# A change to a kernel

A Trainium2 kernel in raw Bass. Each change is traced through the code before it is run; then its result is given, and at the end why.

## The inputs

From the reference program:

~~~python
kernel_name = 'mk_adj_preln_d1_adj_256_ce24c2'
_drawn_inputs = setup_inputs
def setup_inputs(seed: int = 0):
    np.random.seed(seed)
    _w = jnp.asarray
    def _rec_inputs():
        import jax
        import jax.numpy as jnp
        _gk = jax.random.key(seed)
        x = -0.000929 + 1 * jax.random.normal(jax.random.fold_in(_gk, 1), (8192, 256), jnp.float32)
        _a = jax.random.bernoulli(jax.random.fold_in(_gk, 2), 0.000488281, (8192, 8192))
        adj = _a.astype(jnp.int32)
        return x, adj
    x, adj = _rec_inputs()
    def _L0_gnn_setup():
        import jax, jax.numpy as jnp
        import numpy as np
        N, IN_F, H, D = (4096, 256, 4, 64)
        NEG_SLOPE = 0.2
        key = jax.random.key(seed)
        ks = jax.random.split(key, 8)
        s_w = 1.0 / np.sqrt(H * D)
        s_u = 1.0
        return {'inputs': jax.random.normal(ks[0], (N, IN_F), jnp.float32), 'adj_mat': jax.random.randint(ks[1], (N, N), 0, 2, jnp.int32), 'weight': jax.random.normal(ks[2], (IN_F, H * D), jnp.float32) * s_w, 'weight_u': jax.random.normal(ks[3], (H, D, 1), jnp.float32) * s_u, 'weight_v': jax.random.normal(ks[4], (H, D, 1), jnp.float32) * s_u, 'bias': jax.random.normal(ks[5], (1, H * D), jnp.float32) * s_w, 'proj_w': jax.random.normal(ks[6], (H * D, IN_F), jnp.float32) * (1.0 / np.sqrt(IN_F)), 'proj_b': jax.random.normal(ks[7], (H * D,), jnp.float32) * (1.0 / np.sqrt(IN_F))}
    _L0_gnn_all = _L0_gnn_setup()
    _L0_gnn_in = {k: v for k, v in _L0_gnn_all.items() if k in ('weight', 'weight_u', 'weight_v', 'bias', 'proj_w', 'proj_b', )}
    del _L0_gnn_all
    return {
        "x": x,
        "adj": adj,
        "L0_gnn_weight": _L0_gnn_in["weight"],
        "L0_gnn_weight_u": _L0_gnn_in["weight_u"],
        "L0_gnn_weight_v": _L0_gnn_in["weight_v"],
        "L0_gnn_bias": _L0_gnn_in["bias"],
        "L0_gnn_proj_w": _L0_gnn_in["proj_w"],
        "L0_gnn_proj_b": _L0_gnn_in["proj_b"],
    }
def setup_inputs(seed=0):
    import zlib
    import numpy as np
    out = dict(_drawn_inputs(seed))
    spreads = {}
    factors = {}
    for name, (base, spread) in spreads.items():
        noise = np.random.default_rng([zlib.crc32(name.encode()), seed]).standard_normal(out[name].shape)
        drawn = base * np.exp(spread * noise) if base else spread * noise
        out[name] = jnp.asarray(drawn.astype(out[name].dtype))
    for name, factor in factors.items():
        out[name] = (out[name] * factor).astype(out[name].dtype)
    return out
~~~

## The kernel

This version passes the check below. Parts that the changes do not touch are left out, as marked.

~~~python
from contextlib import ExitStack
import concourse.bass as bass
from concourse import mybir
ALU = mybir.AluOpType
ACT = mybir.ActivationFunctionType
F32 = mybir.dt.float32
BF16 = mybir.dt.bfloat16
I32 = mybir.dt.int32
U32 = mybir.dt.uint32
AX_X = mybir.AxisListType.X
P = 128
SLOTS = 16
OWN = 5
SPILL = SLOTS - OWN
BLOCKS = OWN + 1
BITS = 8
LOAD = 4
UNITS = 2
HELD = 4
GS = 2
RING = 3
FIRST = 16
LAST = 16383
NEG = -1e30
SLOPE = 0.2
EPS = 1e-5
class Steps:
    def __init__(self, sem):
        self.sem, self.n = sem, 0
    def __call__(self, ins):
        ins.then_inc(self.sem, 1)
        self.n += 1
        return self.n
def gat_kernel(nc, x, adj, weight, weight_u, weight_v, bias, proj_wT, proj_b, out):
    N, D = x.shape
    H, HD = weight_u.shape[0], weight_u.shape[1]
    HF = H * HD
    KC = D // P
    TILES = N // P
    WORDS = N // BITS
    UT = BITS // UNITS
    BANKS = WORDS // 512
    CANDS = 64
    SEG = WORDS // (CANDS // 8)
    ROW = HF + H
    LOADS = TILES // LOAD
    assert 2 * N - 1 == LAST and LOADS == FIRST
    groups = [(t, GS) for t in range(0, TILES, GS)]
    G = len(groups)
    LATE = G - 2
    counts = [2, 1] * (G // 2 - 2) + [2] * 3
    counts += [0] * (G + 2 - len(counts))
    assert sum(counts) == TILES - FIRST and counts[LATE] == GS and counts[LATE + 1] == 0
    picks = [list(range(FIRST + sum(counts[:g]), FIRST + sum(counts[:g + 1]))) for g in range(G + 2)]
    for g in range(1, G - 1):
        assert FIRST + sum(counts[:g]) >= groups[g][0] + groups[g][1]
    AHEAD = [g for g in range(1, LATE) if FIRST + sum(counts[:g - 1]) >= groups[g][0] + GS]
    gathers = [sum(BLOCKS * groups[q][1] for q in range(g % RING, g + 1, RING)) for g in range(G)]
    R_OFF, R_ROW, R_F2, R_F1 = SLOTS, SLOTS + 1, SLOTS + 2, SLOTS + 2 + H
    REC = R_F1 + H
    SENT = R_F1 - OWN
    E_OFF, E_ROW, E_F2 = R_OFF - OWN, R_ROW - OWN, R_F2 - OWN
    with ExitStack() as ctx:
        def sb(name, shape, dt=F32):
            return ctx.enter_context(nc.sbuf_tensor(name, shape, dt))
        def ps(name, shape):
            return ctx.enter_context(nc.psum_tensor(name, shape, F32))
        def sem(name):
            return ctx.enter_context(nc.semaphore(name))
        table = nc.dram_tensor("support_table", (N, ROW), F32, kind="Internal").ap()
        adj_raw = sb("adj_raw", [P, HELD, UT, WORDS], I32)
        base = sb("base", [P, TILES, HF])
# ... lines 73 to 75 left out
        WIDE = RING * GS * BLOCKS * ROW
        att = sb("att", [P, WIDE])
        gathered = att[:, :].rearrange("p (r b k c) -> p r b k c", r=RING, b=GS, k=BLOCKS)
        XN = 2 * LOAD * D
        x_in = att[:, 0:XN].rearrange("p (b i d) -> p b i d", b=2, i=LOAD)
        xhat = att[:, XN:2 * XN].rearrange("p (b i d) -> p b i d", b=2, i=LOAD)
        SN = 2 * 2 * LOAD * ROW
        stage = att[:, 2 * XN:2 * XN + SN].rearrange("p (b h i c) -> p b h i c", b=2, h=2, i=LOAD)
        assert 2 * XN + SN <= WIDE
        uv_tmp = base[:, TILES - 4:].rearrange("p (q c) d -> p q c d", q=2)
        uv_row = base[:, TILES - 6:TILES - 4]
# ... lines 87 to 91 left out
        before = sb("before", [P, P], BF16)
# ... lines 93 to 119 left out
        held = sb("held", [P, GS, SPILL])
        slot_pen = sb("slot_pen", [P, RING, GS, SPILL])
        mid = sb("mid", [P, GS])
        reach = sb("reach", [P, GS])
        distance = sb("distance", [P, GS, P])
        onehot = sb("onehot", [P, 2, GS, P])
        hT = onehot[:].rearrange("p a b m -> p a (b m)")
        onehotT = sb("onehotT", [P, RING, GS, P])
        edge_rec = sb("edge_rec", [P, 2, GS, SENT])
        edge_slot = sb("edge_slot", [P, GS])
        slot_hot = sb("slot_hot", [P, 2, GS, SPILL])
        slot_nbr = sb("slot_nbr", [P, GS, SPILL])
        edge_nbr = sb("edge_nbr", [P, GS])
        idx = sb("idx", [P, RING, GS, BLOCKS], U32)
        score = sb("score", [P, GS, BLOCKS, H])
        void = sb("void", [P, GS, BLOCKS, H])
# ... lines 136 to 156 left out
        def buffer_of(t):
            return 0 if t <= FIRST else (t - FIRST) % 2
# ... lines 159 to 179 left out
        s_idx_own = sem("own_indices_ready")
# ... lines 181 to 188 left out
        s_cleared = sem("ring_slot_cleared")
# ... lines 190 to 250 left out
        POOL_CONSTS = 18
        W_LOADS = 2 * KC + 4
        block = ctx.enter_context(nc.Block())
        @block.sync
        def _(sp):
            def load_x(g):
                if g >= 2:
                    sp.wait_ge(s_xhat, LOAD * (g - 1))
                    sp.wait_ge(s_basev, LOAD * (g - 1))
                sp.dma_start(x_in[:, g % 2].rearrange("p i d -> p (i d)"), x_v[g]).then_inc(s_x_in[g % 2], 16)
            def load_adj(t):
                for u in range(UNITS):
                    n = UNITS * t + u
                    if n >= HELD:
                        sp.wait_ge(s_adj_used, n - HELD + 1)
                    sp.dma_start(adj_raw[:, n % HELD].rearrange("p s e -> p (s e)"),
                                 adj_v[t // LOAD, t % LOAD, u]).then_inc(s_adj_in[n % HELD], 16)
            load_x(0)
            for dst, src in ((uv_row[:, 0, :], weight_u.rearrange("h d o -> o (h d)")),
                             (uv_row[:, 1, :], weight_v.rearrange("h d o -> o (h d)")),
                             (bias_row[:, :], bias),
                             (projb_row, proj_b.rearrange("(o d) -> o d", o=1))):
                sp.dma_start(dst, src.to_broadcast([P, HF])).then_inc(s_w_in, 16)
            for c in range(KC):
                sp.dma_start(w_all[:, c, 0, 0:HF], proj_wT[c * P:(c + 1) * P, :]).then_inc(s_w_in, 16)
                sp.dma_start(w_all[:, c, 1, 0:HF], weight[c * P:(c + 1) * P, :]).then_inc(s_w_in, 16)
            load_adj(0)
            load_x(1)
            load_adj(1)
            for g in range(2, LOADS):
                load_adj(g)
                load_x(g)
            for t in range(LOADS, TILES):
                load_adj(t)
            for g in range(LOADS - 1):
                sp.wait_ge(s_out, LOAD * (g + 1))
                sp.dma_start(out_v[g], base[:, LOAD * g:LOAD * (g + 1)].rearrange("p i d -> p (i d)")).then_inc(s_stored, 16)
            for t in range(TILES - LOAD, TILES):
                sp.wait_ge(s_out, t + 1)
                sp.dma_start(out_rows[t // LOAD, t % LOAD], base[:, t]).then_inc(s_stored, 16)
            sp.wait_ge(s_stored, 16 * (LOADS - 1 + LOAD))
            sp.wait_ge(s_flag, 1)
            with sp.If(sp.value_load(flag[0:1, 0:1], min_val=0, max_val=1) > 0):
                with sp.Fori(0, LOADS) as gi:
                    for qi in range(LOAD):
                        i = LOAD * gi + qi
                        sp.wait_ge(d_init, i + 1)
                        sp.dma_start(dn_x, x_rows[gi, qi]).then_inc(d_x_in, 16)
                        sp.dma_start(dn_adj, adj_rows[gi, qi]).then_inc(d_adj_in, 16)
                        with sp.Fori(0, LOADS) as gc:
                            for qc in range(LOAD):
                                c = LOAD * gc + qc
                                sp.wait_ge(d_acc, TILES * i + c + i + 1)
                                sp.dma_start(dn_sup, table_rows[gc, qc]).then_inc(d_sup_in, 16)
                        sp.wait_ge(d_out, i + 1)
                        sp.dma_start(out_rows[gi, qi], dn_out).then_inc(d_stored, 16)
                sp.wait_ge(d_stored, 16 * TILES)
        @block.tensor
        def _(pe):
            def transposes(t):
                pe.wait_ge(s_xhat, t + 1)
                if t >= 2:
                    pe.wait_ge(s_hT, t - 1)
                for c in range(KC):
                    mm = nc.tensor.transpose(ps_t[t % 2][:, c * P:(c + 1) * P],
                                             xhat[:, t // LOAD % 2, t % LOAD, c * P:(c + 1) * P], ident[:])
                mm.then_inc(s_xT, 1)
            def project(t):
                pe.wait_ge(s_hT, t + 1)
                if t >= 2:
                    pe.wait_ge(s_staged, t - 1)
                for half in range(2):
                    for c in range(KC):
                        mm = nc.tensor.matmul(ps_proj[t % 2][:, half, 0:ROW], hT[:, t % 2, c * P:(c + 1) * P],
                                              w_all[:, c, half, :], start=(c == 0), stop=(c == KC - 1))
                mm.then_inc(s_proj, 1)
            def pack_places(t):
                if buffer_of(t) == 1 and t == FIRST + 1:
                    pe.wait_ge(s_staged, TILES)
                elif t > 0:
                    pe.wait_ge(s_words_seen, t if t <= FIRST else t - 1)
                for k in range(BANKS):
                    nc.tensor.matmul(ps_words[buffer_of(t)][:, k * 512:(k + 1) * 512], ones_row[:],
                                     place[:, k * 512:(k + 1) * 512], start=True, stop=False)
            def pack_unit(t, u):
                n = UNITS * t + u
                pe.wait_ge(s_adj_in[n % HELD], 16 * (n // HELD + 1))
                for s in range(UT):
                    for k in range(BANKS):
                        mm = nc.tensor.matmul(ps_words[buffer_of(t)][:, k * 512:(k + 1) * 512],
                                              pack_w[:, u * UT + s, :], adj_low[:, n % HELD, s, k * 512:(k + 1) * 512],
                                              start=False, stop=(u == UNITS - 1 and s == UT - 1))
                mm.then_inc(s_adj_used, 1)
            pe.wait_ge(s_pool_const, POOL_CONSTS)
            pe.wait_ge(s_dve_const, 9)
            pack_places(0)
            for u in range(UNITS):
                pack_unit(0, u)
            pe.wait_ge(s_w_in, 16 * W_LOADS)
            pe.wait_ge(s_uv, 2 * KC)
            for g in range(LOADS):
                for q in range(LOAD + 1):
# ... lines 353 to 356 left out
                    if q == 1:
                        pack_places(g + 1)
                    if q > 0 and q % (LOAD // UNITS) == 0:
                        pack_unit(g + 1, q // (LOAD // UNITS) - 1)
            def offsets(g):
                first, size = groups[g]
                pe.wait_ge(s_spilled, g + 1)
                if g > 0:
                    pe.wait_ge(s_rec_sb, g)
                nc.tensor.matmul(ps_list[:, 0:size], before[:], spilled[:, first:first + size], start=True, stop=True)
                nc.tensor.matmul(ps_list[:, GS:GS + size], minus_mid[:], spilled[:, first:first + size],
                                 start=True, stop=True).then_inc(s_offset, 1)
            def edge_records(g):
                first, size = groups[g]
                pe.wait_ge(s_onehot, g + 1)
                pe.wait_ge(s_filed, g + 1)
                for b in range(size):
                    mm = nc.tensor.matmul(ps_rec[:, b], onehot[:, g % 2, b], record[:, first + b, OWN:R_F1],
                                          start=True, stop=True)
                mm.then_inc(s_rec, 1)
            def row_scores(g):
                pe.wait_ge(s_score, g + 1)
                for b in range(groups[g][1]):
                    mm = nc.tensor.matmul(ps_row[:, b].rearrange("p k h -> p (k h)"), onehotT[:, g % RING, b],
                                          score_slot[:, b].rearrange("p k h -> p (k h)"), start=True, stop=True)
                mm.then_inc(s_row, 1)
            def edge_refs(g):
                pe.wait_ge(s_ref, g + 1)
                for b in range(groups[g][1]):
                    mm = nc.tensor.matmul(ps_ref[:, b], onehot[:, g % 2, b], row_ref[:, b], start=True, stop=True)
                mm.then_inc(s_refe, 1)
            def aggregate(g, b):
                if g > 0:
                    last, n = groups[g - 1]
                    pe.wait_ge(s_out, last + min(b, n - 1) + 1)
                pe.wait_ge(s_weighted, groups[g][0] + b + 1)
                for k in range(BLOCKS):
                    mm = nc.tensor.matmul(ps_agg[:, b, 0:ROW], ident[:] if k < OWN else onehotT[:, g % RING, b],
                                          gathered[:, g % RING, b, k], start=(k == 0), stop=(k == BLOCKS - 1))
                mm.then_inc(s_agg, 1)
            pe.wait_ge(s_staged, TILES)
            pack_places(FIRST + 1)
            for u in range(UNITS):
                pack_unit(FIRST + 1, u)
            for g in range(LATE):
                if g not in AHEAD:
                    offsets(g)
                if g in AHEAD:
                    edge_records(g)
                if g >= 2:
                    aggregate(g - 2, 0)
                if g not in AHEAD:
                    edge_records(g)
                if g > 0:
                    row_scores(g - 1)
                if g >= 2:
                    aggregate(g - 2, 1)
                if g > 0:
                    edge_refs(g - 1)
                if g + 1 in AHEAD:
                    offsets(g + 1)
                for t in picks[g]:
                    if t + 2 < TILES - 1:
                        pack_places(t + 2)
                        for u in range(UNITS):
                            pack_unit(t + 2, u)
            offsets(LATE)
            pack_places(TILES - 1)
            for u in range(UNITS // 2):
                pack_unit(TILES - 1, u)
            aggregate(LATE - 2, 0)
            edge_records(LATE)
            row_scores(LATE - 1)
            aggregate(LATE - 2, 1)
            for u in range(UNITS // 2, UNITS - 1):
                pack_unit(TILES - 1, u)
            edge_refs(LATE - 1)
            pack_unit(TILES - 1, UNITS - 1)
            offsets(LATE + 1)
            aggregate(LATE - 1, 0)
            edge_records(LATE + 1)
            row_scores(LATE)
            aggregate(LATE - 1, 1)
            edge_refs(LATE)
            aggregate(LATE, 0)
            row_scores(LATE + 1)
            edge_refs(LATE + 1)
            aggregate(LATE, 1)
            aggregate(LATE + 1, 0)
            pe.wait_ge(s_check, 1)
            nc.tensor.matmul(ps_list[0:1, 0:1], missed[:, 2:3], ones_f[:], start=True, stop=True)
            nc.tensor.matmul(ps_list[0:1, 64:64 + TILES], ones_b[:], spilled[:], start=True,
                             stop=True).then_inc(s_missed, 1)
            aggregate(LATE + 1, 1)
            pe.wait_ge(s_flag, 1)
            with pe.If(pe.value_load(flag[0:1, 0:1], min_val=0, max_val=1) > 0):
                def spread_f1(n):
                    pe.wait_ge(d_diag, n + 1)
                    nc.tensor.matmul(ps_f1, dn_ones, dn_diag, start=True, stop=True).then_inc(d_f1, 1)
                with pe.Fori(0, TILES) as i:
                    pe.wait_ge(d_base, 6 * i + 4)
                    for c in range(KC):
                        mm = nc.tensor.transpose(ps_list[:, c * P:(c + 1) * P], dn_xhat[:, c * P:(c + 1) * P], ident[:])
                    mm.then_inc(d_xT, 1)
                    pe.wait_ge(d_hT, i + 1)
                    for c in range(KC):
                        mm = nc.tensor.matmul(ps_agg[:, 1, 0:HF], hT[:, 0, c * P:(c + 1) * P], w_all[:, c, 0, 0:HF],
                                              start=(c == 0), stop=(c == KC - 1))
                    mm.then_inc(d_proj, 1)
# ... lines 466 to 480 left out
        def _(act):
            step = Steps(s_act)
            def deviation(g):
                act.wait_ge(s_stats, g + 1)
                nc.scalar.activation(std[:], mean_var[:, :, 1], ACT.Sqrt, bias=eps_col[:, 0:1]).then_inc(s_std, 1)
            def transposed(t):
                act.wait_ge(s_xT, t + 1)
                if t >= 2:
                    act.wait_ge(s_proj, t - 1)
                nc.scalar.activation(hT[:, t % 2, :], ps_t[t % 2][:, 0:KC * P], ACT.Relu).then_inc(s_hT, 1)
            def staged(t):
                act.wait_ge(s_proj, t + 1)
                nc.scalar.activation(stage[:, t // LOAD % 2, :, t % LOAD, :], ps_proj[t % 2][:, :, 0:ROW],
                                     ACT.Copy).then_inc(s_staged, 1)
            act.wait_ge(s_dve_const, 9)
            deviation(0)
            for g in range(LOADS):
                for q in range(LOAD + 1):
                    if q < LOAD:
                        transposed(LOAD * g + q)
                    if q == 1 and g >= 2:
                        act.wait_ge(s_based, LOAD * (g - 1))
                        act.wait_ge(s_rows_out[g % 2], 16 * (g // 2))
                    if q > 0:
                        staged(LOAD * g + q - 1)
                    if q == 2 and g + 1 < LOADS:
                        deviation(g + 1)
                act.wait_ge(s_staged, LOAD * (g + 1))
                act.dma_start(table_v[g], stage[:, g % 2, 1].rearrange("p i c -> p (i c)")).then_inc(s_rows_out[g % 2], 16)
            def clear(g, at=0, size=GS):
                if g >= RING:
                    act.wait_ge(s_agg, groups[g - RING][0] + at + size)
                nc.scalar.activation(gathered[:, g % RING, at:at + size, :, HF:],
                                     row_no[:, 0:size * BLOCKS * H].rearrange("p (b k h) -> p b k h", b=size, k=BLOCKS),
                                     ACT.Copy, scale=0.0, bias=NEG).then_inc(s_cleared, 1)
            def distances(g):
                first, size = groups[g]
                act.wait_ge(s_spilled, g + 1)
                if g > 0:
                    act.wait_ge(s_onehot, g)
                nc.scalar.activation(reach[:, 0:size], spilled[:, first:first + size], ACT.Square, scale=0.5)
                nc.scalar.activation(slot_pen[:, g % RING, 0:size], held[:, 0:size], ACT.Copy, scale=-NEG,
                                     bias=NEG).then_inc(s_slot_pen, 1)
                act.wait_ge(s_offset, g + 1)
                n = step(nc.scalar.activation(mid[:, 0:size], ps_list[:, GS:GS + size], ACT.Copy))
                nc.scalar.activation(record[:, first:first + size, R_OFF], ps_list[:, 0:size],
                                     ACT.Copy).then_inc(s_filed, 1)
                act.wait_ge(s_act, n)
                for b in range(size):
                    last = nc.scalar.activation(distance[:, b], edge_odd[:], ACT.Square, scale=0.5,
                                                bias=mid[:, b:b + 1])
                last.then_inc(s_distance, 1)
            def record_edges(g):
                size = groups[g][1]
                act.wait_ge(s_rec, g + 1)
                if g >= 2:
                    act.wait_ge(s_score, g - 1)
                nc.scalar.activation(edge_rec[:, g % 2, 0:size], ps_rec[:, 0:size], ACT.Copy).then_inc(s_rec_sb, 1)
            def exponential(g):
                size = groups[g][1]
                act.wait_ge(s_shifted, g + 1)
                for b in range(size):
                    last = nc.scalar.activation(gathered[:, g % RING, b, :, HF:], shifted[:, b], ACT.Exp)
                last.then_inc(s_exp, 1)
            distances(0)
            for g in range(LATE):
                record_edges(g)
                if g == 0:
                    for b in range(2):
                        act.wait_ge(s_rows_out[b], 16 * (LOADS // 2))
                    act.wait_ge(s_xhat, TILES)
                    act.wait_ge(s_xT, TILES)
                    act.wait_ge(s_based, TILES)
                    for q in range(RING):
                        clear(q)
                if g > 0 and g + 1 not in AHEAD:
                    exponential(g - 1)
                if g + 1 >= RING:
                    clear(g + 1)
                distances(g + 1)
                if g > 0 and g + 1 in AHEAD:
                    exponential(g - 1)
            clear(LATE + 1, 0, 1)
            record_edges(LATE)
            exponential(LATE - 1)
            clear(LATE + 1, 1, 1)
            distances(LATE + 1)
            record_edges(LATE + 1)
            exponential(LATE)
            exponential(LATE + 1)
            act.wait_ge(s_flag, 1)
            with act.If(act.value_load(flag[0:1, 0:1], min_val=0, max_val=1) > 0):
                with act.Fori(0, TILES) as i:
                    act.wait_ge(d_base, 6 * i + 2)
                    nc.scalar.activation(std[:, 0:1], mean_var[:, 0, 1:2], ACT.Sqrt,
                                         bias=eps_col[:, 0:1]).then_inc(d_std, 1)
                    act.wait_ge(d_xT, i + 1)
# ... lines 578 to 585 left out
        def _(pool):
# ... lines 587 to 610 left out
            const(pool.tensor_tensor(bias_row[:], bias_row[:], projb_row, ALU.add))
            assert const.n == POOL_CONSTS
            pool.wait_ge(s_pool_const, POOL_CONSTS)
            for t in range(TILES):
                g, q = t // LOAD, t % LOAD
                if q == 0:
                    pool.wait_ge(s_x_in[g % 2], 16 * (g // 2 + 1))
                pool.tensor_tensor(base[:, t], x_in[:, g % 2, q, :], bias_row[:], ALU.add).then_inc(s_basev, 1)
                pool.wait_ge(s_staged, t + 1)
                pool.tensor_copy(record[:, t, R_F2:].rearrange("p (a h) -> p a h", a=2), stage[:, g % 2, :, q, HF:])
                pool.wait_ge(s_basev, t + 1)
                pool.tensor_tensor(base[:, t], base[:, t], stage[:, g % 2, 0, q, 0:HF], ALU.add).then_inc(s_based, 1)
            for b in range(2):
                pool.wait_ge(s_rows_out[b], 16 * (LOADS // 2))
            def gather(g, b, k):
                pool.indirect_dma_start(gathered[:, g % RING, b, k, :], None, table,
                                        bass.IndirectOffsetOnAxis(idx[:, g % RING, b, k:k + 1], 0),
                                        bounds_check=N - 1, oob_is_err=False).then_inc(s_gather[g % RING], 16)
            def gather_own(g):
                pool.wait_ge(s_idx_own, g + 1)
                pool.wait_ge(s_cleared, g + 1)
                for b in range(groups[g][1]):
                    for k in range(OWN):
                        gather(g, b, k)
            def gather_spill(g):
                pool.wait_ge(s_idx_spill, g + 1)
                for b in range(groups[g][1]):
                    gather(g, b, OWN)
            for g in range(G - 1):
                gather_own(g)
                gather_spill(g)
            for b in range(GS):
                pool.wait_ge(s_idx_own, G + b)
                pool.wait_ge(s_cleared, G + b)
                for k in range(OWN):
                    gather(G - 1, b, k)
            gather_spill(G - 1)
        @block.vector
        def _(dve):
            v = nc.vector
            step = Steps(s_dve)
            const = Steps(s_dve_const)
            def after(n):
                dve.wait_ge(s_dve, n)
            const(v.memset(eps_col[:], EPS))
            const(v.memset(ones_f[:], 1.0))
            const(v.memset(ones_b[:], 1.0))
            const(v.memset(ones_row[:], 1.0))
            const(v.memset(bit_one[:], 1))
            const(v.memset(seg_top[:], 0.0))
            dve.wait_ge(s_pool_const, 11)
# ... lines 662 to 679 left out
            const(v.tensor_copy(missed[:, 3:4], ones_f[:]))
            assert const.n == 9
            def pick_words(t, at):
                ps = ps_words[buffer_of(t)]
                dve.wait_ge(s_adj_used, UNITS * (t + 1))
                for s in range(CANDS // 8):
                    last = v.max(cand[:, s * 8:(s + 1) * 8], ps[:, s * SEG:(s + 1) * SEG])
                last.then_inc(s_words_seen, 1)
                dve.wait_ge(s_words_seen, t + 1)
                v.tensor_tensor(seg_top[:], seg_top[:], cand[:, 7::8], ALU.max)
                after(step(v.max(words[:, at, 0:8], cand[:])))
                after(step(v.match_replace(cand_rest[:], words[:, at, 0:8], cand[:], 0.0)))
                return step(v.max(words[:, at, 8:16], cand_rest[:]))
            def split_words(first, size, n):
                k = size * SLOTS
                after(n)
                after(step(v.tensor_copy(words_i[:, 0:k], words[:, 0:size].rearrange("p b k -> p (b k)"))))
                wide = words_i[:, 0:k].unsqueeze(2).to_broadcast([P, k, BITS])
                v.tensor_tensor(marks[:, 0:k], wide, bit_mask[:].unsqueeze(1).to_broadcast([P, k, BITS]),
                                ALU.bitwise_and)
                after(step(v.scalar_tensor_tensor(codes_i[:, 0:k], wide, WORDS - 1,
                                                  bit_code[:].unsqueeze(1).to_broadcast([P, k, BITS]),
                                                  ALU.bitwise_and, ALU.bitwise_xor)))
                after(step(v.scalar_tensor_tensor(codes[:, 0:size].rearrange("p b e -> p (b e)"),
                                                  marks[:, 0:k].rearrange("p k b -> p (k b)"), 0.0,
                                                  codes_i[:, 0:k].rearrange("p k b -> p (k b)"), ALU.is_gt, ALU.mult)))
                for b in range(size):
                    t = first + b
                    after(step(v.max(record[:, t, 0:8], codes[:, b])))
                    after(step(v.match_replace(codes_rest[:], record[:, t, 0:8], codes[:, b], 0.0)))
                    n = step(v.max(record[:, t, 8:16], codes_rest[:]))
                return n
            for g in range(LOADS):
                dve.wait_ge(s_x_in[g % 2], 16 * (g // 2 + 1))
# ... lines 714 to 729 left out
                picked = split_words(g, 1, pick_words(g, 0))
            def list_own(g, at=0, size=GS):
                first = groups[g][0] + at
                mine = slice(at, at + size)
                after(picked)
                if g > 0:
                    dve.wait_ge(s_slot_pen, g)
                nbr = record[:, first:first + size, 0:SLOTS]
                n = step(v.tensor_single_scalar(held[:, mine], nbr[:, :, OWN:], 0.0, ALU.is_gt))
                if g >= RING:
                    dve.wait_ge(s_gather[g % RING], 16 * gathers[g - RING])
                v.tensor_scalar(idx[:, g % RING, mine, 0:OWN], nbr[:, :, 0:OWN], -1.0, float(LAST), ALU.mult,
                                ALU.add).then_inc(s_idx_own, 1)
                after(n)
                with nc.allow_low_precision(reason="counts up to 11 are exact"):
                    n = v.tensor_reduce(spilled[:, first:first + size], held[:, mine], AX_X, ALU.add)
                if at + size == GS:
                    n.then_inc(s_spilled, 1)
            def one_hot(g):
                size = groups[g][1]
                dve.wait_ge(s_distance, g + 1)
                for b in range(size):
                    last = v.tensor_scalar(onehot[:, g % 2, b], distance[:, b], reach[:, b:b + 1], None, ALU.is_lt)
                last.then_inc(s_onehot, 1)
            def list_spill(g):
                size = groups[g][1]
                rec = edge_rec[:, g % 2, 0:size]
                hot = slot_hot[:, g % 2, 0:size]
                dve.wait_ge(s_rec_sb, g + 1)
                after(step(v.tensor_scalar(edge_slot[:, 0:size], rec[:, :, E_OFF], -1.0, edge_at[:, 0:1], ALU.mult,
                                           ALU.add)))
                after(step(v.tensor_tensor(hot, slot_no[:].unsqueeze(1).to_broadcast([P, size, SPILL]),
                                           edge_slot[:, 0:size].unsqueeze(2).to_broadcast([P, size, SPILL]),
                                           ALU.is_equal)))
                after(step(v.tensor_tensor(slot_nbr[:, 0:size], hot, rec[:, :, 0:SPILL], ALU.mult)))
                after(step(v.tensor_reduce(edge_nbr[:, 0:size], slot_nbr[:, 0:size], AX_X, ALU.add)))
                v.tensor_scalar(idx[:, g % RING, 0:size, OWN], edge_nbr[:, 0:size], -1.0, float(LAST), ALU.mult,
                                ALU.add).then_inc(s_idx_spill, 1)
                for b in range(size):
                    v.tensor_scalar(onehotT[:, g % RING, b], row_no[:], rec[:, b, E_ROW:E_ROW + 1], None, ALU.is_equal)
            def scores(g):
                first, size = groups[g]
                rows = gathered[:, g % RING, 0:size]
                sc, vd = score[:, 0:size], void[:, 0:size]
                dve.wait_ge(s_gather[g % RING], 16 * gathers[g])
                f2 = record[:, first:first + size, R_F2:R_F1]
                v.tensor_tensor(sc[:, :, 0:OWN], rows[:, :, 0:OWN, HF:],
                                f2.unsqueeze(2).to_broadcast([P, size, OWN, H]), ALU.add)
                after(step(v.tensor_tensor(sc[:, :, OWN], rows[:, :, OWN, HF:],
                                           edge_rec[:, g % 2, 0:size, E_F2:], ALU.add)))
                flat = sc.rearrange("p b k h -> p (b k h)")
                after(step(v.scalar_tensor_tensor(flat, flat, SLOPE, flat, ALU.mult, ALU.max)))
                vflat = vd.rearrange("p b k h -> p (b k h)")
                after(step(v.tensor_single_scalar(vflat, flat, 0.0, ALU.is_equal)))
                own = row_score[:, 0:size, 0:OWN].rearrange("p b k h -> p b (k h)")
                v.scalar_tensor_tensor(own, vd[:, :, 0:OWN].rearrange("p b k h -> p b (k h)"), NEG,
                                       sc[:, :, 0:OWN].rearrange("p b k h -> p b (k h)"), ALU.mult, ALU.add)
                after(step(v.scalar_tensor_tensor(sc[:, :, OWN], vd[:, :, OWN], NEG, sc[:, :, OWN], ALU.mult,
                                                  ALU.add)))
                v.tensor_tensor(score_slot[:, 0:size],
                                slot_hot[:, g % 2, 0:size].unsqueeze(3).to_broadcast([P, size, SPILL, H]),
                                sc[:, :, OWN].unsqueeze(2).to_broadcast([P, size, SPILL, H]),
                                ALU.mult).then_inc(s_score, 1)
            def row_maximum(g):
                size = groups[g][1]
                dve.wait_ge(s_row, g + 1)
                dve.wait_ge(s_slot_pen, g + 1)
                after(step(v.tensor_tensor(row_score[:, 0:size, OWN:], ps_row[:, 0:size],
                                           slot_pen[:, g % RING, 0:size].unsqueeze(3).to_broadcast(
                                               [P, size, SPILL, H]), ALU.add)))
                after(step(v.tensor_reduce(row_max[:, 0:size], row_score[:, 0:size].rearrange("p b k h -> p b h k"),
                                           AX_X, ALU.max)))
                flat = row_max[:, 0:size].rearrange("p b h -> p (b h)")
                v.scalar_tensor_tensor(row_ref[:, 0:size].rearrange("p b h -> p (b h)"), flat, 0.1 * NEG, flat,
                                       ALU.is_gt, ALU.mult).then_inc(s_ref, 1)
            def shift(g):
                size = groups[g][1]
                dve.wait_ge(s_ref, g + 1)
                if g > 0:
                    dve.wait_ge(s_exp, g)
                v.tensor_tensor(shifted[:, 0:size, 0:OWN], row_score[:, 0:size, 0:OWN],
                                row_ref[:, 0:size].unsqueeze(2).to_broadcast([P, size, OWN, H]), ALU.subtract)
                dve.wait_ge(s_refe, g + 1)
                v.tensor_tensor(shifted[:, 0:size, OWN], score[:, 0:size, OWN], ps_ref[:, 0:size],
                                ALU.subtract).then_inc(s_shifted, 1)
            def weigh(g):
                dve.wait_ge(s_exp, g + 1)
                for b in range(groups[g][1]):
                    rows = gathered[:, g % RING, b]
                    r = rows[:, :, 0:HF].rearrange("p k (h d) -> p k h d", h=H)
                    v.tensor_tensor(r, r, rows[:, :, HF:].unsqueeze(3).to_broadcast([P, BLOCKS, H, HD]),
                                    ALU.mult).then_inc(s_weighted, 1)
            def output(g, b):
                t = groups[g][0] + b
                dve.wait_ge(s_agg, t + 1)
                after(step(v.tensor_single_scalar(denom[:, b], ps_agg[:, b, HF:ROW], 0.5, ALU.max)))
                after(step(v.reciprocal(rdenom[:, b], denom[:, b])))
                for h in range(H):
                    cols = slice(h * HD, (h + 1) * HD)
                    last = v.scalar_tensor_tensor(base[:, t, cols], ps_agg[:, b, cols], rdenom[:, b, h:h + 1],
                                                  base[:, t, cols], ALU.mult, ALU.add)
                last.then_inc(s_out, 1)
            list_own(0)
            for g in range(LATE):
                if g in AHEAD:
                    one_hot(g)
                n = pick_words(picks[g][0], 0)
                if g == 0:
                    dve.wait_ge(s_based, TILES)
                if g in AHEAD:
                    list_spill(g)
                else:
                    one_hot(g)
                if g > 0:
                    scores(g - 1)
                if g not in AHEAD:
                    list_spill(g)
                if g + 1 in AHEAD:
                    list_own(g + 1)
                if g > 0:
                    row_maximum(g - 1)
                if g >= 2:
                    output(g - 2, 0)
                for t in picks[g][1:]:
                    n = pick_words(t, 1)
                if g > 0:
                    shift(g - 1)
                picked = split_words(picks[g][0], len(picks[g]), n)
                if g + 1 not in AHEAD:
                    list_own(g + 1)
                if g >= 2:
                    output(g - 2, 1)
                if g > 0:
                    weigh(g - 1)
            picked = split_words(TILES - 2, 1, pick_words(TILES - 2, 0))
            list_own(LATE + 1, 0, 1)
            one_hot(LATE)
            scores(LATE - 1)
            list_spill(LATE)
            row_maximum(LATE - 1)
            output(LATE - 2, 0)
            shift(LATE - 1)
            output(LATE - 2, 1)
            picked = split_words(TILES - 1, 1, pick_words(TILES - 1, 0))
            list_own(LATE + 1, 1, 1)
            weigh(LATE - 1)
            one_hot(LATE + 1)
            scores(LATE)
            list_spill(LATE + 1)
            row_maximum(LATE)
            output(LATE - 1, 0)
            shift(LATE)
            output(LATE - 1, 1)
            weigh(LATE)
            scores(LATE + 1)
            output(LATE, 0)
            row_maximum(LATE + 1)
            v.tensor_reduce(missed[:, 0:1], record[:, :, SLOTS - 1], AX_X, ALU.max)
            after(step(v.tensor_reduce(missed[:, 1:2], seg_top[:], AX_X, ALU.max)))
            after(step(v.tensor_single_scalar(missed[:, 1:2], missed[:, 1:2], float(WORDS), ALU.is_ge)))
            v.tensor_tensor(missed[:, 2:3], missed[:, 1:2], missed[:, 0:1], ALU.add).then_inc(s_check, 1)
            shift(LATE + 1)
            weigh(LATE + 1)
            output(LATE, 1)
            output(LATE + 1, 0)
            output(LATE + 1, 1)
            dve.wait_ge(s_missed, 1)
            v.tensor_single_scalar(verdict[:, 0:1], ps_list[0:1, 0:1], 0.0, ALU.not_equal)
            after(step(v.tensor_reduce(verdict[:, 1:2], ps_list[0:1, 64:64 + TILES], AX_X, ALU.max)))
            after(step(v.tensor_single_scalar(verdict[:, 2:3], verdict[:, 1:2], float(P), ALU.is_gt)))
            v.tensor_tensor(flag[:], verdict[:, 0:1], verdict[:, 2:3], ALU.max).then_inc(s_flag, 1)
            dve.wait_ge(s_flag, 1)
            with dve.If(dve.value_load(flag[0:1, 0:1], min_val=0, max_val=1) > 0):
                LINKS = [8, 8]
                def dense_scores(i, c, second, link):
                    n = 2 * TILES * i + TILES * second + c
                    v.tensor_copy(dn_adjf, dn_adjp[:, bass.ds(c * P, P)])
                    v.tensor_tensor(dn_diag, ident[:].unsqueeze(1).to_broadcast([P, H, P]),
                                    record[:, bass.ds(c, 1), R_F1:].rearrange("p o h -> p h o").to_broadcast([P, H, P]),
                                    ALU.mult).then_inc(d_diag, 1)
                    dve.wait_ge(d_f1, n + 1)
                    link(v.tensor_tensor(dn_s, ps_f1, record[:, bass.ds(i, 1), R_F2:R_F1].rearrange(
                        "p o h -> p h o").to_broadcast([P, H, P]), ALU.add))
                    link(v.scalar_tensor_tensor(dn_s, dn_s, SLOPE, dn_s, ALU.mult, ALU.max))
                    link(v.tensor_tensor(dn_s, dn_s, dn_adjf.unsqueeze(1).to_broadcast([P, H, P]), ALU.mult))
                    link(v.tensor_scalar(dn_zero, dn_s, 0.0, NEG, ALU.is_equal, ALU.mult))
                    link(v.tensor_tensor(dn_s, dn_s, dn_zero, ALU.add))
                def chain(at, second):
                    n = [0]
                    def link(ins):
                        n[0] += 1
                        ins.then_inc(d_chain[second], 1)
                        dve.wait_ge(d_chain[second], LINKS[second] * at + n[0])
                    return n, link
                with dve.Fori(0, TILES) as i:
                    v.memset(dn_acc, 0.0).then_inc(d_tail, 1)
# ... lines 926 to 952 left out
                    with dve.Fori(0, TILES) as c:
                        n, link = chain(TILES * i + c, 0)
                        dense_scores(i, c, 0, link)
                        link(v.tensor_reduce(dn_part, dn_s, AX_X, ALU.max))
                        link(v.tensor_tensor(dn_max, dn_max, dn_part, ALU.max))
                        link(v.scalar_tensor_tensor(dn_ref, dn_max, 0.1 * NEG, dn_max, ALU.is_gt, ALU.mult))
                        assert n[0] == LINKS[0]
                    with dve.Fori(0, TILES) as c:
                        at = TILES * i + c
# ... lines 962 to 971 left out
                        dve.sem_inc(d_acc)
                    v.tensor_single_scalar(dn_den, dn_den, 0.5, ALU.max).then_inc(d_tail, 1)
                    dve.wait_ge(d_tail, 8 * i + 6)
                    v.reciprocal(dn_rden, dn_den).then_inc(d_tail, 1)
# ... lines 976 to 981 left out
def kernel(x, adj, L0_gnn_weight, L0_gnn_weight_u, L0_gnn_weight_v, L0_gnn_bias, L0_gnn_proj_w, L0_gnn_proj_b):
# ... lines 983 to 991 left out
    for name, a in given.items():
        a = _np.ascontiguousarray(a)
        arrays[f"in_{name}"] = a
        args.append(nc.dram_tensor(f"in_{name}", a.shape, _mybir.dt.from_np(a.dtype), kind="ExternalInput").ap())
    out = nc.dram_tensor("out", tuple(x.shape), F32, kind="ExternalOutput").ap()
# ... lines 997 to 1000 left out
~~~

## The check

Each version is built for the chip and then run in the instruction-level simulator with its race detector on. The run must end, and the outputs must be finite and agree with the reference within bounds. A version can fail by a data race, a semaphore race, a deadlock, NaN or inf, wrong values, a read of memory that it has not written, or a refusal by the build. The simulator fills memory that was never written with NaN and refuses most reads of bytes that still belong to an earlier tile.

## Change 1, to the kernel above

~~~diff
--- before.py
+++ after.py
@@ -54,7 +54,11 @@
     picks = [list(range(FIRST + sum(counts[:g]), FIRST + sum(counts[:g + 1]))) for g in range(G + 2)]
     for g in range(1, G - 1):
         assert FIRST + sum(counts[:g]) >= groups[g][0] + groups[g][1]
-    AHEAD = [g for g in range(1, LATE) if FIRST + sum(counts[:g - 1]) >= groups[g][0] + GS]
+    AHEAD = [g for g in range(G) if FIRST + sum(counts[:max(g - 1, 0)]) >= groups[g][0] + GS]
+    SOLO = len(AHEAD)
+    assert AHEAD == list(range(SOLO)) and RING <= SOLO < LATE
+    def listed(g, b):
+        return g + 1 if g < SOLO else SOLO + GS * (g - SOLO) + b + 1
     gathers = [sum(BLOCKS * groups[q][1] for q in range(g % RING, g + 1, RING)) for g in range(G)]
     R_OFF, R_ROW, R_F2, R_F1 = SLOTS, SLOTS + 1, SLOTS + 2, SLOTS + 2 + H
     REC = R_F1 + H
@@ -398,22 +402,21 @@
             pack_places(FIRST + 1)
             for u in range(UNITS):
                 pack_unit(FIRST + 1, u)
+            offsets(0)
             for g in range(LATE):
-                if g not in AHEAD:
+                if g >= SOLO:
                     offsets(g)
-                if g in AHEAD:
+                else:
                     edge_records(g)
-                if g >= 2:
-                    aggregate(g - 2, 0)
-                if g not in AHEAD:
+                for b in range(GS):
+                    if g >= 2:
+                        aggregate(g - 2, b)
+                if g >= SOLO:
                     edge_records(g)
                 if g > 0:
                     row_scores(g - 1)
-                if g >= 2:
-                    aggregate(g - 2, 1)
-                if g > 0:
                     edge_refs(g - 1)
-                if g + 1 in AHEAD:
+                if g + 1 < SOLO:
                     offsets(g + 1)
                 for t in picks[g]:
                     if t + 2 < TILES - 1:
@@ -421,17 +424,16 @@
                         for u in range(UNITS):
                             pack_unit(t + 2, u)
             offsets(LATE)
+            aggregate(LATE - 2, 0)
             pack_places(TILES - 1)
             for u in range(UNITS // 2):
                 pack_unit(TILES - 1, u)
-            aggregate(LATE - 2, 0)
             edge_records(LATE)
             row_scores(LATE - 1)
+            edge_refs(LATE - 1)
+            for u in range(UNITS // 2, UNITS):
+                pack_unit(TILES - 1, u)
             aggregate(LATE - 2, 1)
-            for u in range(UNITS // 2, UNITS - 1):
-                pack_unit(TILES - 1, u)
-            edge_refs(LATE - 1)
-            pack_unit(TILES - 1, UNITS - 1)
             offsets(LATE + 1)
             aggregate(LATE - 1, 0)
             edge_records(LATE + 1)
@@ -443,11 +445,11 @@
             edge_refs(LATE + 1)
             aggregate(LATE, 1)
             aggregate(LATE + 1, 0)
+            aggregate(LATE + 1, 1)
             pe.wait_ge(s_check, 1)
             nc.tensor.matmul(ps_list[0:1, 0:1], missed[:, 2:3], ones_f[:], start=True, stop=True)
             nc.tensor.matmul(ps_list[0:1, 64:64 + TILES], ones_b[:], spilled[:], start=True,
                              stop=True).then_inc(s_missed, 1)
-            aggregate(LATE + 1, 1)
             pe.wait_ge(s_flag, 1)
             with pe.If(pe.value_load(flag[0:1, 0:1], min_val=0, max_val=1) > 0):
                 def spread_f1(n):
@@ -553,13 +555,17 @@
                     act.wait_ge(s_based, TILES)
                     for q in range(RING):
                         clear(q)
-                if g > 0 and g + 1 not in AHEAD:
+                if g + 1 >= SOLO:
+                    for b in range(GS):
+                        clear(g + 1, b, 1)
+                elif g + 1 >= RING:
+                    clear(g + 1)
+                if g + 1 < SOLO:
+                    distances(g + 1)
+                if g > 0:
                     exponential(g - 1)
-                if g + 1 >= RING:
-                    clear(g + 1)
-                distances(g + 1)
-                if g > 0 and g + 1 in AHEAD:
-                    exponential(g - 1)
+                if g + 1 >= SOLO:
+                    distances(g + 1)
             clear(LATE + 1, 0, 1)
             record_edges(LATE)
             exponential(LATE - 1)
@@ -626,24 +632,24 @@
                 pool.indirect_dma_start(gathered[:, g % RING, b, k, :], None, table,
                                         bass.IndirectOffsetOnAxis(idx[:, g % RING, b, k:k + 1], 0),
                                         bounds_check=N - 1, oob_is_err=False).then_inc(s_gather[g % RING], 16)
-            def gather_own(g):
-                pool.wait_ge(s_idx_own, g + 1)
-                pool.wait_ge(s_cleared, g + 1)
-                for b in range(groups[g][1]):
+            def gather_own(g, *only):
+                for b in only or range(groups[g][1]):
+                    pool.wait_ge(s_idx_own, listed(g, b))
+                    pool.wait_ge(s_cleared, listed(g, b))
                     for k in range(OWN):
                         gather(g, b, k)
             def gather_spill(g):
                 pool.wait_ge(s_idx_spill, g + 1)
                 for b in range(groups[g][1]):
                     gather(g, b, OWN)
-            for g in range(G - 1):
+            for g in range(SOLO):
                 gather_own(g)
-                gather_spill(g)
-            for b in range(GS):
-                pool.wait_ge(s_idx_own, G + b)
-                pool.wait_ge(s_cleared, G + b)
-                for k in range(OWN):
-                    gather(G - 1, b, k)
+                if g + 1 < SOLO:
+                    gather_spill(g)
+            for g in range(SOLO, G):
+                gather_own(g, 0)
+                gather_spill(g - 1)
+                gather_own(g, 1)
             gather_spill(G - 1)
         @block.vector
         def _(dve):
@@ -812,9 +818,9 @@
                 dve.wait_ge(s_refe, g + 1)
                 v.tensor_tensor(shifted[:, 0:size, OWN], score[:, 0:size, OWN], ps_ref[:, 0:size],
                                 ALU.subtract).then_inc(s_shifted, 1)
-            def weigh(g):
+            def weigh(g, *only):
                 dve.wait_ge(s_exp, g + 1)
-                for b in range(groups[g][1]):
+                for b in only or range(groups[g][1]):
                     rows = gathered[:, g % RING, b]
                     r = rows[:, :, 0:HF].rearrange("p k (h d) -> p k h d", h=H)
                     v.tensor_tensor(r, r, rows[:, :, HF:].unsqueeze(3).to_broadcast([P, BLOCKS, H, HD]),
@@ -831,32 +837,42 @@
                 last.then_inc(s_out, 1)
             list_own(0)
             for g in range(LATE):
-                if g in AHEAD:
+                due = [t for t in picks[g] if g + 1 >= SOLO and t < groups[g + 2][0]]
+                if 0 < g < SOLO:
                     one_hot(g)
                 n = pick_words(picks[g][0], 0)
+                if due:
+                    picked = split_words(due[0], 1, n)
+                    list_own(g + 1, due[0] % GS, 1)
                 if g == 0:
                     dve.wait_ge(s_based, TILES)
-                if g in AHEAD:
+                if g == 0 or g >= SOLO:
+                    one_hot(g)
+                else:
                     list_spill(g)
-                else:
-                    one_hot(g)
                 if g > 0:
                     scores(g - 1)
-                if g not in AHEAD:
+                if g == 0 or g >= SOLO:
                     list_spill(g)
-                if g + 1 in AHEAD:
+                if g + 1 < SOLO:
                     list_own(g + 1)
-                if g > 0:
-                    row_maximum(g - 1)
+                elif groups[g + 1][0] < picks[g][0]:
+                    list_own(g + 1, 0, 1)
                 if g >= 2:
                     output(g - 2, 0)
+                if g > 0:
+                    row_maximum(g - 1)
                 for t in picks[g][1:]:
-                    n = pick_words(t, 1)
+                    n = pick_words(t, 0 if due else 1)
                 if g > 0:
                     shift(g - 1)
-                picked = split_words(picks[g][0], len(picks[g]), n)
-                if g + 1 not in AHEAD:
-                    list_own(g + 1)
+                if due:
+                    for t in picks[g][1:]:
+                        picked = split_words(t, 1, n)
+                        if t in due:
+                            list_own(g + 1, t % GS, 1)
+                else:
+                    picked = split_words(picks[g][0], len(picks[g]), n)
                 if g >= 2:
                     output(g - 2, 1)
                 if g > 0:
@@ -869,28 +885,30 @@
             row_maximum(LATE - 1)
             output(LATE - 2, 0)
             shift(LATE - 1)
-            output(LATE - 2, 1)
+            weigh(LATE - 1, 0)
             picked = split_words(TILES - 1, 1, pick_words(TILES - 1, 0))
             list_own(LATE + 1, 1, 1)
-            weigh(LATE - 1)
+            weigh(LATE - 1, 1)
             one_hot(LATE + 1)
+            output(LATE - 2, 1)
             scores(LATE)
             list_spill(LATE + 1)
             row_maximum(LATE)
             output(LATE - 1, 0)
             shift(LATE)
+            weigh(LATE, 0)
             output(LATE - 1, 1)
-            weigh(LATE)
+            weigh(LATE, 1)
             scores(LATE + 1)
             output(LATE, 0)
             row_maximum(LATE + 1)
+            shift(LATE + 1)
+            weigh(LATE + 1)
+            output(LATE, 1)
             v.tensor_reduce(missed[:, 0:1], record[:, :, SLOTS - 1], AX_X, ALU.max)
             after(step(v.tensor_reduce(missed[:, 1:2], seg_top[:], AX_X, ALU.max)))
             after(step(v.tensor_single_scalar(missed[:, 1:2], missed[:, 1:2], float(WORDS), ALU.is_ge)))
             v.tensor_tensor(missed[:, 2:3], missed[:, 1:2], missed[:, 0:1], ALU.add).then_inc(s_check, 1)
-            shift(LATE + 1)
-            weigh(LATE + 1)
-            output(LATE, 1)
             output(LATE + 1, 0)
             output(LATE + 1, 1)
             dve.wait_ge(s_missed, 1)
~~~

### Trace

1. The hunks in order.
 - Constants: AHEAD recomputed, SOLO and `listed` added.
 - PE: offsets(0) hoisted; both aggregates placed before row_scores; tail reordered; the s_check matmuls into ps_list moved after the last aggregate.
 - ACT: clear is split per tile from group SOLO on and moved ahead of exponential; distances comes before exponential below SOLO (s_cleared, s_agg, s_offset).
 - Pool: gathers wait per tile on s_idx_own and s_cleared; gather_spill(g-1) lies between the two halves of gather_own(g).
 - DVE: weigh takes single tiles; the main loop has `due`, with per-tile split_words and list_own (words, record, held, idx, spilled, s_idx_own, s_spilled); tail reordered.

2. Constants. TILES=64, G=32, LATE=30. counts is [2,1] fourteen times, then 2,2,2 for 28..30, then zeros; the sum is 48.
 - Sums: S(24)=36, S(25)=38, S(26)=39, S(27)=41, S(28)=42, S(29)=44, S(30)=46.
 - AHEAD test 16+S(g-1) >= 2g+2: g=25 gives 52>=52, g=26 gives 54>=54, g=27 gives 55>=56, false; g=28 57>=58, g=29 58>=60, g=30 60>=62 and g=31 62>=64 are false too.
 - AHEAD is 0..26 and SOLO=27. `assert AHEAD == list(range(SOLO)) and RING <= SOLO < LATE` holds.
 - `listed` gives 28,29 for group 27, 30,31 for 28, and 36,37 for 31.

3. First trips: can they lock?
 - PE: offsets(0), edge_records(0) (s_onehot 1, s_filed 1), then offsets(1), which needs s_spilled 2 and s_rec_sb 1. DVE at g=0 does pick_words, one_hot(0), list_spill(0), list_own(1). ACT does record_edges(0), the three clears, distances(1). The chain advances.
 - At g=1 edge_records(1) needs one_hot(1), which DVE runs first; row_scores(0) needs scores(0), whose gathers need list_spill(0) and clear(0). Both have run.

4. Middle trip g=10: does the ACT order form a cycle?
 - clear(11) waits s_agg 18, given by aggregate(8,0) and (8,1), now directly after edge_records(10). They need s_out 15 and 16, from output(8-1, b) in DVE trip 9, and weigh(8) at the end of DVE trip 9.
 - distances(11) waits s_offset 12, from offsets(11), behind edge_refs(9), behind row_maximum(9). row_maximum(9) needs s_slot_pen 10, from distances(9), two trips back.
 - exponential(9) then needs shift(9), which needs only s_exp 9 and s_refe 10. No cycle.

5. Do reused buffers survive in that trip? slot_pen[11%3] was last read by row_maximum(8) in DVE trip 9, before one_hot(10), and `act.wait_ge(s_onehot, g)` in distances(11) waits for that. onehotT[10%3] was read by aggregate(7,1), covered by output(7,1) at the end of trip 9. onehot[10%2] was read by edge_refs(8), covered by shift(8). These close.

6. DVE trip g=26, the first with `due`. picks[26] starts at 16+39=55 and holds 55, 56. groups[28][0]=56, so due=[55]. Group 27 is tiles 54, 55.
 - After pick_words(55,0): `list_own(g + 1, due[0] % GS, 1)` is list_own(27, 1, 1), the second tile of the group.
 - Then list_spill(26) and scores(25).
 - Then `elif groups[g + 1][0] < picks[g][0]`, 54 < 55, so list_own(27, 0, 1), the first tile.
 The halves therefore run in the order 1, 0. s_idx_own goes 27 to 28 when idx[:,0,1,0:5] is written (27%3=0), and to 29 when idx[:,0,0,0:5] is.

7. What does Pool take 28 to mean? `for b in only or ...` with `pool.wait_ge(s_idx_own, listed(g, b))`: gather_own(27, 0) waits for 28, then issues five gathers with offsets `idx[:, g % RING, b, k:k + 1]` at b=0. The value 28 was posted by tile b=1. The count names the wrong half.

8. Could another wait hold Pool until list_own(27,0,1) has run? Pool also waits s_cleared >= 28.
 - That is clear(27,0,1) in ACT trip 26. It waits s_agg >= groups[24][0]+1 = 49, from aggregate(24,0), which needs weigh(24), in DVE trip 25. record_edges(26) ahead of it needs edge_records(26), hence one_hot(26), at the top of DVE trip 26, and s_score 25, from scores(24) in trip 25. exponential(25), which would need shift(25), comes after the clear.
 - The Pool instructions before are gather_own(25), gather_spill(25), gather_own(26); gather_spill(26) is behind gather_own(27,0). Group 26's waits are s_idx_own 27 and s_cleared 27, both from trip 25.
 None of these follows list_own(27,0,1). The DVE write of idx[:,0,0,0:5] and the gathers' read of it are unordered. The DVE write waits only for gathers[24], the old group's reads.

9. How wide is the window? Between the two list_own calls DVE runs list_spill(26) and scores(25), a long stretch. If Pool goes early, idx slot 0, b=0 still holds group 24's indices, so tile 54 would fetch tile 48's neighbours: finite but wrong, not NaN. The address is in range.

10. Does the same order hurt s_spilled? `if at + size == GS` posts s_spilled 28 at the b=1 half, before spilled[:,54] is written.
 - ACT distances(27) comes after exponential(25), which waits s_shifted 26 from shift(25), behind list_own(27,0,1) on DVE's strict FIFO.
 - PE offsets(27) comes after edge_refs(25), waiting s_ref 26, from row_maximum(25), also behind it.
 Those two readers are ordered by accident of position; Pool has no such wait.

11. Trip g=27: picks=[57], groups[29][0]=58, due=[57]; group 28 is 56, 57. list_own(28,1,1) comes first, then 56 < 57 gives list_own(28,0,1). Same reversal, against waits 30 and 31. In trips 28 and 29 due is [58,59] and [60,61], with 58 < 58 and 60 < 60 false, so b runs 0, 1 correctly.

12. Remaining places. words at slot 0 with `pick_words(t, 0 if due else 1)` matches split_words(t, 1, n). weigh in halves posts s_weighted once per tile in order. The last aggregate before the s_check matmuls only removes overlap; it waits weigh(LATE+1), placed before s_check on DVE. PSUM bank placement is in left-out lines and is not judged.

13. Weighing. Build rules and early trips look sound, with no lock found. The first fault is at group 27: Pool's first-half gathers are released by the second half's index write, so the DVE write of idx and the gather's read have nothing between them. The missing order is present on every schedule, while wrong values follow only on some. The forecast is a data race on idx.

Verdict before the run: it fails with a data race (chance of passing: 4 in 100).

### Result

The version failed with a data race.

~~~text
RaceCondition: Single-core race (core 0)
WRITE(idx) without proper synchronization with prior op READ(idx) that updates rows_gathered0 to 1744, but this WRITE only waited on rows_gathered0 >= 1728.
Prior Instruction I-6281 :  PL DMACopy out=[dt.float32@att_set:[[9360, 128], [1, 260]]] in=[dt.float32@support_table_set:[[260, 8192], [1, 260]], dt.uint32@idx_set:[[36, 128], [1, 1]], R[Pool_val_8191_6279]] queue=qPoolDynamic mode=Copy oob_is_err=False cce_op=AluOpType.bypass single_packet=False ant_dge_precooked=False  update:S[rows_gathered0]+=16
Current Instruction I-10078 : DVE TensorScalarPtr wait:S[rows_gathered0]>=1728 out=[dt.uint32@idx_set:[[36, 128], [1, 5]]] in=[dt.float32@record_set+1404:[[1664, 128], [1, 5]], -1, 16383] op0=AluOpType.mult reverse0=False op1=AluOpType.add reverse1=False apply_transpose=False is_tensor_scalar_addr=False is_scalar_tensor_tensor=False is_tensor_tensor_scan=False negate_second_output=False  update:S[own_indices_ready]++1
~~~

## Trying a fix

Steps 6 to 8 found this fault. The write to idx from record_set+1404 is tile 54 (54 x 26), and 1728 is 16 * gathers[24]. The read that raises rows_gathered0 to 1744 is group 27's first gather. Tile 54 must be listed before tile 55, and likewise 56 before 57.

~~~diff
--- before.py
+++ after.py
@@ -843,4 +843,6 @@
                 n = pick_words(picks[g][0], 0)
                 if due:
+                    if groups[g + 1][0] < due[0]:
+                        list_own(g + 1, 0, 1)
                     picked = split_words(due[0], 1, n)
                     list_own(g + 1, due[0] % GS, 1)
@@ -857,6 +859,4 @@
                 if g + 1 < SOLO:
                     list_own(g + 1)
-                elif groups[g + 1][0] < picks[g][0]:
-                    list_own(g + 1, 0, 1)
                 if g >= 2:
                     output(g - 2, 0)
~~~

Counts 28 and 30 now come from the b=0 halves and 29 and 31 from b=1, as `listed` assumes; s_spilled 28 and 29 also follow both halves. Tiles 54 and 56 were split a trip earlier, and the moved calls wait for nothing that the second halves did not already wait for, so no lock is added. The remaining risk is a fault in the reordered tail that the early stop hid; traced, its waits close. Chance of passing: 88 in 100.

The patched version passed the check.

The run confirms that the patched kernel passes and that the reordered tail hid no second fault that this check finds; it was not run on a chip. The patch cures the fault and keeps the per-tile counts. It gives up only having the due half listed first. "Tile 54 must be listed before tile 55" is too strong: with `listed(27, 1)`, 29, awaited before half 0, Pool would be ordered too, at the cost of that overlap. Group 28's share was not tested alone.

## Why change 1 failed

A count tells its waiter how many posts have run, not which tile's, so where each half has its own post and no other wait orders the read, the half that the waiter then reads must be among those posts. Here Pool waits for the number that `listed` gives each half, and half 0's post must be counted by 28. The rule comes from the code and the message. Before the change, one instruction wrote the own indices of both halves of group 27 and posted one count, so no half could be taken for the other. A chip could be harmed too: the engines run in parallel, and an early gather would use group 24's indices, tile 48's (not run).

The trace in hindsight. The forecast of a data race on idx was right. Steps 6 to 8 decided it: the reversed halves, the count 28 and the absence of another wait for Pool.

False: step 4, "needs only s_exp 9 and s_refe 10": shift(9) also waits for `s_ref` 10, which row_maximum(9) has posted by then. Step 8's "waits only for gathers[24]" is true of the write's wait on Pool; the other waits ahead of it in list_own, `after(picked)` and `dve.wait_ge(s_slot_pen, g)`, do not wait for this read.

Step 9's "a long stretch" is a guess without timing, but the failing run shows that the gather did come first. Step 11's second reversal, group 28, was not reached by the failing run; the patched version lists both groups in order.

To carry over. When one counting semaphore is split into per-tile posts, list the posts in the producer's program order for every branch and check that, by the count the consumer waits for, the tile it then reads has been posted. A later count is safe too, if waiting for it causes no lock.
